# A change to a kernel

A Trainium2 kernel in raw Bass. Each change is traced through the code before it is run; then its result is given, and at the end why.

## The inputs

From the reference program:

~~~python
kernel_name = 'mk_flamingo_gated_d2_seqx_r4_698d0b'
~~~

The reference program's inputs, by name, type and shape:

~~~text
x: float32 [32, 112, 256]
ctx_768: float32 [32, 375, 192]
g_xattn: float32 [2]
g_ffn: float32 [2]
L0_xattn_Wq: float32 [256, 256]
L0_xattn_Wk: float32 [256, 192]
L0_xattn_Wv: float32 [256, 192]
L0_xattn_Wo: float32 [256, 256]
L0_xattn_bo: float32 [256]
L0_ffn_W: float32 [256, 256]
L0_ffn_b: float32 [256]
L0_ffn_lora_down: float32 [4, 100]
L0_ffn_lora_up: float32 [50, 4]
L0_ffn_down_aux: float32 [100, 256]
L0_ffn_up_aux: float32 [256, 50]
L1_xattn_Wq: float32 [256, 256]
L1_xattn_bq: float32 [256]
L1_xattn_Wk: float32 [192, 256]
L1_xattn_bk: float32 [256]
L1_xattn_Wv: float32 [192, 256]
L1_xattn_bv: float32 [256]
L1_ffn_W_qkv: float32 [256, 768]
L1_ffn_b_qkv: float32 [768]
L1_ffn_W_gate: float32 [256, 8]
L1_ffn_b_gate: float32 [8]
L1_ffn_W_experts: float32 [8, 256, 256]
L1_ffn_b_experts: float32 [8, 256]
~~~

## The kernel

This version passes the check below. Parts that the changes do not touch are left out, as marked.

~~~python
from contextlib import ExitStack
import concourse.bass as bass
from concourse import mybir
F32 = mybir.dt.float32
F16 = mybir.dt.float16
U32 = mybir.dt.uint32
ALU = mybir.AluOpType
ACT = mybir.ActivationFunctionType
AX = mybir.AxisListType
P = 128
SX = 16.0
SW = 256.0
SP = 1024.0
SZ = 4.0
EPS = 1e-5
DMA = 16
PEEL = 4
class Chain:
    def __init__(self, sem, steps, by=1):
        self.sem, self.steps, self.by = sem, steps.split(), by
    def after(self, step, b):
        return b * (self.by * len(self.steps)) + self.by * (self.steps.index(step) + 1)
def past(b):
    return not (isinstance(b, int) and b < 0)
def flamingo_kernel(nc, x, ctx_dup, consts, gates, bias_rows, w_lin, lora_downT, down_aux, lora_upT, up_auxT,
                    w_l1qT, w_l1kT, b_l1q, w_qk, w_vg, b_stack, w_exp, b_exp, out):
    NB, LQ, D = x.shape
    _, LKP, NKC, DUP = ctx_dup.shape
    LK = LKP * NKC
    KD = D // P
    H0, HD0 = 4, D // 4
    H1, HD1 = 16, D // 16
    E = w_exp.shape[2]
    NG = 4
    HG = H1 // NG
    with ExitStack() as ctx:
        def sb(name, shape, dt=F32):
            return ctx.enter_context(nc.sbuf_tensor(name, shape, dt))
        def pair(name, shape):
            return sb(name + "_hi", shape, F16), sb(name + "_lo", shape, F16)
        def chain(name, steps, by=1):
            return Chain(ctx.enter_context(nc.semaphore(name)), steps, by)
        def sem(name):
            return ctx.enter_context(nc.semaphore(name))
        bank = [ctx.enter_context(nc.psum_tensor(f"bank{n}", [P, 512], F32)) for n in range(8)]
# ... lines 46 to 54 left out
        gsc = sb("gsc", [LQ, 6])
# ... lines 56 to 70 left out
        wqk_hi, wqk_lo = pair("wqks", [P, KD, NQK])
        wvg_hi, wvg_lo = pair("wvgs", [P, KD, NVG])
# ... lines 73 to 76 left out
        b_A = stack[:, 0:D + 1]
        b_qk = stack[:, D + 1:D + 1 + NQK]
        b_vg = stack[:, D + 1 + NQK:NST]
# ... lines 80 to 87 stand in the diff
        def kvT0_lo(g): return kv[g][:, LK:2 * LK]
        def kvT1(g): return kv[g][:, 2 * LK:3 * LK]
        def kvn(g, part):
            o = 3 * LK + part * NKC * DUP
            return kv[g][0:LKP, o:o + NKC * DUP].rearrange("p (c d) -> p c d", c=NKC)
        k_hi, k_lo = pair("k", [P, KD, LK])
        v_hi, v_lo = pair("v", [LKP, NKC, H0, HD0 + 1])
        xin, xg = sb("xin", [LQ, D]), sb("xg", [LQ, D])
        x1, x1g = sb("x1", [LQ, D]), sb("x1g", [LQ, D])
        x2, x2g = sb("x2", [LQ, D]), sb("x2g", [LQ, D])
        x3, acc, xout = sb("x3", [LQ, D]), sb("acc", [LQ, D]), sb("xout", [LQ, D])
# ... lines 99 to 111 stand in the diff
        qc = sb("qc", [LQ, 1])
        mx1, mm1, nb1, rs1 = (sb(n, [LQ, 1]) for n in ("mx1", "mm1", "nb1", "rs1"))
        rr1, gr1 = sb("rr1", [LQ, 1]), sb("gr1", [LQ, 1])
        p1 = sb("p1", [LQ, LK])
        p1T_hi, p1T_lo = pair("p1T", [LKP, NKC, LQ])
        z_hi, z_lo = sb("z_hi", [P, KD, LQ], F16), sb("z_lo", [P, LQ], F16)
        q2_hi, q2_lo = pair("q2", [P, KD, LQ])
        k2_hi, k2_lo = pair("k2", [P, KD, 2, LQ])
        v2_hi, v2_lo = pair("v2", [LQ, H1, HD1 + 1])
        mg, ng, eg, sg = sb("mg", [LQ, 1]), sb("ng", [LQ, 1]), sb("eg", [LQ, E]), sb("sg", [LQ, 1])
        top, topi, topf = sb("top", [LQ, 8]), sb("topi", [LQ, 8], U32), sb("topf", [LQ, 2])
        pick0, pick1, comb = sb("pick0", [LQ, E]), sb("pick1", [LQ, E]), sb("comb", [LQ, E])
# ... lines 124 to 131 stand in the diff
            return 8 * c + [0, 1, 4, 5][r] + 2 * g
        loads = [sem(n) for n in ("consts_loaded", "linear_loaded", "lora_loaded", "layer1_loaded", "ffn1_loaded",
                                  "experts_loaded")]
        prep, prep_pe, prep_act, prep_pool = sem("prep_dve"), sem("prep_pe"), sem("prep_act"), sem("prep_pool")
        ctx_in = chain("ctx_in", "c", DMA)
        x_in = chain("x_in", "x", DMA)
        copyAB = chain("copyAB", "c", DMA)
        copyBC = chain("copyBC", "c", DMA)
        stored = chain("stored", "c", DMA)
        kvT = [chain(f"kvT{n}", "ps hi lo") for n in range(2)]
# ... lines 142 to 148 stand in the diff
        sc0 = [chain(f"sc0_{h}", "ps max negmax exp") for h in range(H0)]
        pt0 = [chain(f"pt0_{h}", "ps hi lo") for h in range(H0)]
        pv0 = chain("pv0", "ps recip norm")
        oTs = chain("oTs", "ps hi lo")
        wo_s = chain("wo_s", "ps x1")
        f0_s = chain("f0_s", "ps x2")
        qps = chain("qps", "ps hi lo c")
        sc1 = chain("sc1", "ps max max_c bias exp")
        rr1_s = chain("rr1_s", "recip gated")
        pt1 = chain("pt1", "ps hi lo")
        zs = chain("zs", "ps hi lo stack")
# ... lines 160 to 168 stand in the diff
        cb_s = chain("cb_s", "ps sum")
        fin = chain("fin", "sum")
        block = ctx.enter_context(nc.Block())
# ... lines 172 to 187 left out
                    sp.wait_ge(kvT[1].sem, kvT[1].after("ps", b - 1))
                if past(b - 1):
                    sp.wait_ge(kvn_split.sem, kvn_split.after("scaled", b - 1))
# ... lines 191 to 193 left out
                    sp.wait_ge(xg_s.sem, xg_s.after("sum", b - 1))
                if past(b - 1):
                    sp.wait_ge(ln[0].sem, ln[0].after("xn", b - 1))
# ... lines 197 to 214 left out
                        sp.wait_ge(zs.sem, zs.after("ps", b - 1))
# ... lines 216 to 218 left out
                    sp.wait_ge(kvT[1].sem, kvT[1].after("lo", a))
                    sp.wait_ge(kvn_split.sem, kvn_split.after("lo", a))
# ... lines 221 to 224 left out
                    sp.wait_ge(fin.sem, fin.after("sum", d))
# ... lines 226 to 237 left out
        def _(pe):
            mm = pe.matmul
            def group(o, terms):
                for n, (w, m) in enumerate(terms):
                    last = mm(o, w, m, start=(n == 0), stop=(n == len(terms) - 1))
                return last
            def three(wh, wl, mh, ml):
                return [(wh, mh), (wh, ml), (wl, mh)]
# ... lines 246 to 250 left out
            for c in range(KD):
                last = mm(bank[2][:, c * D:(c + 1) * D], t2[:, c * P:(c + 1) * P], uaT[:], start=True, stop=True)
            last.then_inc(prep_pe, 1)
            pe.wait_ge(loads[3], 3 * DMA)
            for m in range(KD):
# ... lines 256 to 262 stand in the diff
                if n == 0:
                    if past(a - 1):
                        pe.wait_ge(vproj[1].sem, vproj[1].after("lo", a - 1))
                else:
                    pe.wait_ge(kvT[0].sem, kvT[0].after("lo", a))
                for c in range(NKC):
                    last = pe.transpose(bank[0][:, c * LKP:(c + 1) * LKP], cin[:, c, n * P:(n + 1) * P],
                                        ident[0:LKP, 0:LKP])
                last.then_inc(kvT[n].sem, 1)
# ... lines 272 to 276 left out
            def project_k(m, a):
                if m == 0:
                    pe.wait_ge(kvT[1].sem, kvT[1].after("lo", a))
                else:
                    pe.wait_ge(kproj[0].sem, kproj[0].after("lo", a))
                group(bank[0][:, 0:LK], kv_terms(WK, slice(m * P, (m + 1) * P), slice(0, LK), True))\
                    .then_inc(kproj[m].sem, 1)
            def project_v(n, a):
                before = kproj[1] if n == 0 else vproj[0]
                pe.wait_ge(before.sem, before.after("lo", a))
                for k, c in enumerate([(0, 1), (2,)][n]):
                    last = group(bank[0][0:LKP, k * D:(k + 1) * D],
                                 kv_terms(WV, slice(0, D), slice(c * LKP, (c + 1) * LKP), False))
                last.then_inc(vproj[n].sem, 1)
            def norm_T(n, b, bk, free, step, fb):
                pe.wait_ge(ln[n].sem, ln[n].after("xn", b))
# ... lines 293 to 299 left out
                pe.wait_ge(xTs[0].sem, xTs[0].after("lo", b))
# ... lines 301 to 309 left out
            def scores0(h, b):
                pe.wait_ge(qs.sem, qs.after("lo", b))
                pe.wait_ge(kproj[1].sem, kproj[1].after("lo", b))
                if h == 0:
                    if past(b - 1):
                        pe.wait_ge(oTs.sem, oTs.after("lo", b - 1))
# ... lines 316 to 320 left out
            T_BANK = [2, 3, 4, 2]
            def probs0_T(h, b):
                pe.wait_ge(sc0[h].sem, sc0[h].after("exp", b))
                if h < 3:
                    pe.wait_ge(sc0[h + 1].sem, sc0[h + 1].after("exp", b))
                else:
                    pe.wait_ge(pt0[0].sem, pt0[0].after("lo", b))
                for c in range(NKC):
                    last = pe.transpose(bank[T_BANK[h]][0:LKP, c * LQ:(c + 1) * LQ], p0[:, h, c * LKP:(c + 1) * LKP],
                                        ident[0:LQ, 0:LQ])
                last.then_inc(pt0[h].sem, 1)
            def values0(b):
# ... lines 333 to 339 stand in the diff
                pe.wait_ge(pv0.sem, pv0.after("norm", b))
                pe.wait_ge(pt0[2].sem, pt0[2].after("lo", b))
                for c in range(KD):
                    last = pe.transpose(bank[4][:, c * LQ:(c + 1) * LQ], o0[:, c * P:(c + 1) * P], ident[0:LQ, 0:LQ])
                last.then_inc(oTs.sem, 1)
            def project_o(b):
                pe.wait_ge(oTs.sem, oTs.after("lo", b))
                group(bank[2][0:LQ, 0:D], [t for c in range(KD) for t in three(
                    oT_hi[:, c, :], oT_lo[:, c, :], lin_hi[:, WO, c, :], lin_lo[:, WO, c, :])]).then_inc(wo_s.sem, 1)
            def ffn0(c_):
                pe.wait_ge(xTs[1].sem, xTs[1].after("lo", c_))
# ... lines 351 to 353 left out
            def query_keys(c_):
                pe.wait_ge(xTs[2].sem, xTs[2].after("lo", c_))
# ... lines 356 to 363 left out
            def scores1(c_):
                pe.wait_ge(qps.sem, qps.after("c", c_))
                pe.wait_ge(copyBC.sem, copyBC.after("c", c_))
                group(bank[1][0:LQ, 0:LK],
                      [(qp_hi[:, 0, :], kvT0_hi(2)), (qp_hi[:, 0, :], kvT0_lo(2)), (qp_lo[:, 0, :], kvT0_hi(2)),
                       (qp_hi[:, 1, :], kvT1(2)), (qp_lo[:, 1, :], kvT1(2))]).then_inc(sc1.sem, 1)
            def probs1_T(c_):
                pe.wait_ge(sc1.sem, sc1.after("exp", c_))
                for c in range(NKC):
                    last = pe.transpose(bank[1][0:LKP, c * LQ:(c + 1) * LQ], p1[:, c * LKP:(c + 1) * LKP],
                                        ident[0:LQ, 0:LQ])
                last.then_inc(pt1.sem, 1)
            def sums1(c_):
                pe.wait_ge(pt1.sem, pt1.after("lo", c_))
                for m in range(KD):
                    cols = slice(m * P, (m + 1) * P)
                    last = group(bank[1][:, m * LQ:(m + 1) * LQ], [t for c in range(NKC) for t in three(
                        kvn(2, 0)[:, c, cols], kvn(2, 1)[:, c, cols], p1T_hi[:, c, :], p1T_lo[:, c, :])])
                last.then_inc(zs.sem, 1)
            def out1(c_):
                pe.wait_ge(zs.sem, zs.after("stack", c_))
                h, l = lin_hi[:, WV1], lin_lo[:, WV1]
                group(bank[1][0:LQ, 0:D], [(z_hi[:, 0, :], h[:, 0, :]), (z_hi[:, 0, :], l[:, 0, :]), (z_lo[:], h[:, 0, :]),
                                           (z_hi[:, 1, :], h[:, 1, :]), (z_hi[:, 1, :], l[:, 1, :])])\
                    .then_inc(o1_s.sem, 1)
            def project_qk(d):
                pe.wait_ge(xTs[3].sem, xTs[3].after("lo", d))
                if past(d - 1):
                    pe.wait_ge(cb_s.sem, cb_s.after("sum", d - 1))
# ... lines 393 to 400 left out
                    pe.wait_ge(moe[NG - 1].sem, moe[NG - 1].after("odd", d - 1))
# ... lines 402 to 418 left out
            def experts(j, d):
# ... lines 420 to 422 left out
                    pe.wait_ge(moe[j - 1].sem, moe[j - 1].after("odd", d))
# ... lines 424 to 428 left out
            def probs2_T(j, d):
                pe.wait_ge(sc2[1].sem, sc2[1].after("exp", d))
                if j >= 2:
                    pe.wait_ge(pt2[j - 2].sem, pt2[j - 2].after("lo", d))
                for s in range(HG):
                    last = pe.transpose(bank[5 + j % 2][0:LQ, s * LQ:(s + 1) * LQ], p2[:, HG * j + s, :],
                                        ident[0:LQ, 0:LQ])
                last.then_inc(pt2[j].sem, 1)
            def values2(d):
                pe.wait_ge(pt2[3].sem, pt2[3].after("lo", d))
# ... lines 439 to 445 stand in the diff
                pe.wait_ge(gate_s.sem, gate_s.after("bias", d))
                pe.transpose(bank[6][0:E, 0:LQ], cgb[:], ident[0:LQ, 0:LQ]).then_inc(cT_s.sem, 1)
            def expert_bias(d):
                pe.wait_ge(cT_s.sem, cT_s.after("copy", d))
# ... lines 450 to 499 stand in the diff
        def _(act):
            act.wait_ge(loads[0], 3 * DMA)
            act.activation(th[:], gate_in[:], ACT.Tanh).then_inc(prep_act, 1)
            def hi(ch, step, b, dst, src, scale, free, fstep, fb):
                act.wait_ge(ch.sem, ch.after(step, b))
                if past(fb):
                    act.wait_ge(free.sem, free.after(fstep, fb))
                act.activation(dst, src, ACT.Copy, scale=scale).then_inc(ch.sem, 1)
            def cols(n, k, w, rows=P):
                return bank[n][0:rows, 0:k * w].rearrange("p (k w) -> p k w", k=k)
# ... lines 510 to 513 left out
            def k_hi_part(m, a):
                hi(kproj[m], "ps", a, k_hi[:, m, :], bank[0][:, 0:LK], 1 / SW, sc0[3], "ps", a - 1)
            def v_hi_part(n, a):
                cs = [slice(0, 2), slice(2, 3)][n]
                k = cs.stop - cs.start
                act.wait_ge(vproj[n].sem, vproj[n].after("ps", a))
                if past(a - 1):
                    act.wait_ge(pv0.sem, pv0.after("ps", a - 1))
                act.activation(v_hi[:, cs, :, 0:HD0], cols(0, k, D, LKP).rearrange("p c (h e) -> p c h e", h=H0),
                               ACT.Copy, scale=1 / SW).then_inc(vproj[n].sem, 1)
            def exp0(h, b):
                act.wait_ge(sc0[h].sem, sc0[h].after("negmax", b))
                if past(b - 1):
                    act.wait_ge(pt0[h].sem, pt0[h].after("ps", b - 1))
# ... lines 528 to 534 stand in the diff
                    act.wait_ge(pt1.sem, pt1.after("ps", c - 1))
                if past(c - 1):
                    act.wait_ge(rr1_s.sem, rr1_s.after("recip", c - 1))
                act.activation(p1[:], bank[1][0:LQ, 0:LK], ACT.Exp, bias=nb1[:], scale=SX ** -2, accum_out=rs1[:])\
                    .then_inc(sc1.sem, 1)
            def qk_hi(d):
                hi(qk_s, "ps", d, q2_hi[:], cols(6, 2, LQ), 1 / SW, sc2[1], "ps", d - 1)
                for s in range(2):
                    last = act.activation(k2_hi[:, :, s, :], bank[6][:, 2 * LQ:4 * LQ].rearrange("p (k w) -> p k w", k=2),
                                          ACT.Identity, scale=parity[:, s:s + 1])
                last.then_inc(qk_s.sem, 1)
            def v2_hi_part(d):
                act.wait_ge(vg_s.sem, vg_s.after("ps", d))
                if past(d - 1):
                    act.wait_ge(pv2.sem, pv2.after("ps", d - 1))
                act.activation(v2_hi[:, :, 0:HD1], bank[7][0:LQ, 0:D].rearrange("p (h e) -> p h e", h=H1), ACT.Copy,
                               scale=1 / SW).then_inc(vg_s.sem, 1)
            def gate_exp(d):
                act.wait_ge(vg_s.sem, vg_s.after("negmax", d))
                if past(d - 1):
                    act.wait_ge(gate_s.sem, gate_s.after("recip", d - 1))
                act.activation(eg[:], bank[7][0:LQ, D:D + E], ACT.Exp, bias=ng[:], scale=1 / (SX * SW), accum_out=sg[:])\
                    .then_inc(vg_s.sem, 1)
            def exp2(c, d):
                act.wait_ge(sc2[c].sem, sc2[c].after("negmax", d))
                for j in (2 * c, 2 * c + 1):
                    if past(d - 1):
                        act.wait_ge(pt2[j].sem, pt2[j].after("ps", d - 1))
                for s in range(8):
# ... lines 564 to 606 stand in the diff
            ts, stt, tt = dve.tensor_scalar, dve.scalar_tensor_tensor, dve.tensor_tensor
            done = [0]
            def prepared(ins):
# ... lines 610 to 612 left out
            def split_w(dh, dl, src, scale=SW):
                prepared(ts(dh, src, scale, None, ALU.mult))
                prepared(stt(dl, src, scale, dh, ALU.mult, ALU.subtract))
# ... lines 616 to 636 left out
            prepared(dve.memset(v_hi[:, :, :, HD0:HD0 + 1], 1.0))
            prepared(dve.memset(v_lo[:, :, :, HD0:HD0 + 1], 0.0))
            prepared(dve.memset(v2_hi[:, :, HD1:HD1 + 1], 1.0))
            prepared(dve.memset(v2_lo[:, :, HD1:HD1 + 1], 0.0))
            prepared(dve.memset(ones16[:], SX))
            dve.wait_ge(prep_act, 1)
            for n, s in enumerate((1 / (SX * SW), 1 / (SX * SW), 1 / (SZ * SW), 1 / (SX * SW), 1.0, 1 / SX)):
                prepared(ts(gsc[:, n:n + 1], th[:, min(n, 3):min(n, 3) + 1], s, None, ALU.mult))
# ... lines 645 to 651 stand in the diff
                dve.wait_ge(ch.sem, ch.after("hi", b))
                if past(fb):
                    dve.wait_ge(free.sem, free.after(fstep, fb))
                stt(dst, src, scale, dst_hi, ALU.mult, ALU.subtract).then_inc(ch.sem, 1)
            def stats(n, src, ready, step, b):
                dve.wait_ge(ready.sem, ready.after(step, b))
                if past(b - 1):
                    dve.wait_ge(ln[n].sem, ln[n].after("mean_var", b - 1))
                dve.bn_stats(ln_st[n][:], src[:]).then_inc(ln[n].sem, 1)
            def mean_var(n, b):
                dve.wait_ge(ln[n].sem, ln[n].after("stats", b))
                dve.nop(nofuse=True)
                dve.bn_aggr(ln_mv[n][:], ln_st[n][:]).then_inc(ln[n].sem, 1)
            def ctxT_lo(n, a):
# ... lines 666 to 672 left out
            def v_lo_part(n, a):
                cs = [slice(0, 2), slice(2, 3)][n]
                k = cs.stop - cs.start
                dve.wait_ge(vproj[n].sem, vproj[n].after("hi", a))
                if past(a - 1):
                    dve.wait_ge(pv0.sem, pv0.after("ps", a - 1))
                for m, c in enumerate(range(cs.start, cs.stop)):
                    last = stt(v_lo[:, c, :, 0:HD0],
# ... lines 681 to 683 left out
            def max0(h, b):
                dve.wait_ge(sc0[h].sem, sc0[h].after("ps", b))
                if past(b - 1):
                    dve.wait_ge(sc0[h].sem, sc0[h].after("negmax", b - 1))
                dve.tensor_reduce(mx0[:, h:h + 1], bank[[4, 2, 3, 4][h]][0:LQ, 0:LK], AX.X, ALU.max)\
                    .then_inc(sc0[h].sem, 1)
            def negmax0(h, b):
                dve.wait_ge(sc0[h].sem, sc0[h].after("max", b))
                if past(b - 1):
# ... lines 693 to 699 stand in the diff
                dve.reciprocal(rec0[:].rearrange("p (h o) -> p h o", o=1), pv[:, :, HD0:HD0 + 1]).then_inc(pv0.sem, 1)
                dve.wait_ge(pv0.sem, pv0.after("recip", b))
                if past(b - 1):
                    dve.wait_ge(oTs.sem, oTs.after("ps", b - 1))
                tt(o0[:].rearrange("p (h e) -> p h e", h=H0), pv[:, :, 0:HD0],
                   rec0[:].rearrange("p (h o) -> p h o", o=1).broadcast_to([LQ, H0, HD0]), ALU.mult)\
                    .then_inc(pv0.sem, 1)
            def residual(ch, step, b, dst, bk, gate, base, base_s, frees):
                dve.wait_ge(ch.sem, ch.after("ps", b))
                dve.wait_ge(base_s.sem, base_s.after("sum", b))
# ... lines 710 to 713 left out
            def query_const(c):
                dve.wait_ge(qps.sem, qps.after("lo", c))
                if past(c - 1):
                    dve.wait_ge(sc1.sem, sc1.after("bias", c - 1))
                ts(qc[:], bank[1][0:LQ, KD * LQ:KD * LQ + 1], 1 / (SX * SW), None, ALU.mult).then_inc(qps.sem, 1)
            def max1(c):
                dve.wait_ge(sc1.sem, sc1.after("ps", c))
# ... lines 721 to 733 left out
                dve.wait_ge(rr1_s.sem, rr1_s.after("recip", c))
                if past(c - 1):
                    dve.wait_ge(o1_s.sem, o1_s.after("x3", c - 1))
# ... lines 737 to 739 left out
                dve.wait_ge(zs.sem, zs.after("hi", c))
                if past(c - 1):
                    dve.wait_ge(o1_s.sem, o1_s.after("ps", c - 1))
# ... lines 743 to 745 left out
            def out1_sum(c):
                dve.wait_ge(rr1_s.sem, rr1_s.after("gated", c))
                residual(o1_s, "x3", c, x3, 1, gr1[:, 0:1], x2g, x2g_s, [(ln[3], "xn"), (acc_s, "sum")])
# ... lines 749 to 751 left out
                    dve.wait_ge(sc2[1].sem, sc2[1].after("ps", d - 1))
# ... lines 753 to 760 left out
                    dve.wait_ge(pv2.sem, pv2.after("ps", d - 1))
# ... lines 762 to 770 left out
            def gate_top2(d):
                dve.wait_ge(vg_s.sem, vg_s.after("exp", d))
                if past(d - 1):
                    dve.wait_ge(gate_s.sem, gate_s.after("pick1", d - 1))
                dve.nop(nofuse=True)
                dve.max(top[:], eg[:]).then_inc(gate_s.sem, 1)
                dve.wait_ge(gate_s.sem, gate_s.after("top", d))
                dve.nop(nofuse=True)
                dve.max_index(topi[:], top[:], eg[:]).then_inc(gate_s.sem, 1)
                dve.wait_ge(gate_s.sem, gate_s.after("index", d))
                dve.tensor_copy(topf[:], topi[:, 0:2]).then_inc(gate_s.sem, 1)
                dve.wait_ge(gate_s.sem, gate_s.after("indexf", d))
                if past(d - 1):
                    dve.wait_ge(gate_s.sem, gate_s.after("comb", d - 1))
                ts(pick0[:], iota, topf[:, 0:1], top[:, 0:1], ALU.is_equal, ALU.mult).then_inc(gate_s.sem, 1)
# ... lines 786 to 798 stand in the diff
            def max2(c, d):
                dve.wait_ge(sc2[c].sem, sc2[c].after("ps", d))
                if past(d - 1):
                    dve.wait_ge(sc2[c].sem, sc2[c].after("negmax", d - 1))
                for n in range(2):
                    o = 8 * c + 4 * n
                    dve.tensor_reduce(mx2[:, o:o + 4], cols(5 + n, 4, LQ, LQ), AX.X, ALU.max).then_inc(sc2[c].sem, 1)
                dve.wait_ge(sc2[c].sem, sc2[c].after("max_b", d))
                if past(d - 1):
# ... lines 808 to 829 stand in the diff
                dve.reciprocal(rec2[:].rearrange("p (h o) -> p h o", o=1), pv[:, :, HD1:HD1 + 1]).then_inc(pv2.sem, 1)
                dve.wait_ge(pv2.sem, pv2.after("recip", d))
                if past(d - 1):
                    dve.wait_ge(fin.sem, fin.after("sum", d - 1))
# ... lines 834 to 914 stand in the diff
                pool.nop(nofuse=True)
                pool.tensor_scalar(ln_ve[n][:], ln_mv[n][:, 1:2], EPS, None, ALU.add).then_inc(ln[n].sem, 1)
# ... lines 917 to 927 stand in the diff
                    pool.wait_ge(free.sem, free.after(fstep, b - 1))
                pool.tensor_tensor(dst[:], src[:], gbrow[:, n, :], ALU.add).then_inc(ch.sem, 1)
            def split_ctx(a):
                pool.wait_ge(ctx_in.sem, ctx_in.after("c", a))
# ... lines 932 to 961 stand in the diff
def kernel(x, ctx_768, g_xattn, g_ffn, L0_xattn_Wq, L0_xattn_Wk, L0_xattn_Wv, L0_xattn_Wo, L0_xattn_bo, L0_ffn_W,
           L0_ffn_b, L0_ffn_lora_down, L0_ffn_lora_up, L0_ffn_down_aux, L0_ffn_up_aux, L1_xattn_Wq, L1_xattn_bq,
# ... lines 964 to 969 left out
    B, LQ, D = x.shape
    LK, DK = ctx_768.shape[1:]
# ... lines 972 to 979 left out
    E = L1_ffn_W_gate.shape[1]
# ... lines 981 to 1017 left out
~~~

## The check

Each version is built for the chip and then run in the instruction-level simulator with its race detector on. The run must end, and the outputs must be finite and agree with the reference within bounds. A version can fail by a data race, a semaphore race, a deadlock, NaN or inf, wrong values, a read of memory that it has not written, or a refusal by the build. The simulator fills memory that was never written with NaN and refuses most reads of bytes that still belong to an earlier tile. The race detector takes semaphore waits and drains, with what follows from them, as order. Queue order serves between TensorE's matmuls and transposes, except in the row-tile case below; on another engine it does not order a compute instruction's write after an earlier compute instruction's read, whatever the distance. It also counts as data races, when nothing orders them, two engines on one PSUM bank and 32-partition quadrant, reads included; two matmuls from different row tiles of one tiling mode into one bank and quadrant; and two Pool instructions in which different Q7 cores both read or both write the same 16 partitions, the cores being counted from each operand's start partition. A wait on an engine's compute instruction covers its earlier compute instructions. Most reads of SBUF or PSUM bytes last written under another tensor's name are refused, padding included.

## Change 1, to the kernel above

~~~diff
--- before.py
+++ after.py
@@ -80,8 +80,8 @@
         wex = sb("wex", [P, KD, E, D])
         wex_hi, wex_lo = pair("wexs", [P, KD, E, D])
         bex = sb("bex", [E, D])
+        cinS = sb("cinS", [LKP, NKC, DUP])
         cin = sb("cin", [LKP, NKC, DUP])
-        cinS = sb("cinS", [LKP, NKC, DUP])
         NKV = 3 * LK + 2 * NKC * DUP
         kv = [sb(f"kv{g}", [P, NKV], F16) for g in "ABC"]
         def kvT0_hi(g): return kv[g][:, 0:LK]
@@ -99,13 +99,14 @@
         ln_st = [sb(f"ln{n}_st", [LQ, 6]) for n in range(4)]
         ln_mv = [sb(f"ln{n}_mv", [LQ, 2]) for n in range(4)]
         ln_ve = [sb(f"ln{n}_ve", [LQ, 1]) for n in range(4)]
+        ln_sh = [sb(f"ln{n}_sh", [LQ, 1]) for n in range(4)]
         ln_rs = [sb(f"ln{n}_rs", [LQ, 1]) for n in range(4)]
         xn = [sb(f"xn{n}", [LQ, D]) for n in range(4)]
         xT = [pair(f"xT{n}", [P, KD, LQ]) for n in range(4)]
         q_hi, q_lo = pair("q", [P, KD, LQ])
         mx0, nb0 = sb("mx0", [LQ, H0]), sb("nb0", [LQ, H0])
         p0 = sb("p0", [LQ, H0, LK])
-        p0T_hi, p0T_lo = pair("p0T", [LKP, H0, NKC, LQ])
+        p0T_hi, p0T_lo = pair("p0T", [LKP, H0, NKC, P])
         rec0, o0 = sb("rec0", [LQ, H0]), sb("o0", [LQ, D])
         oT_hi, oT_lo = pair("oT", [P, KD, LQ])
         qp_hi, qp_lo = pair("qp", [P, KD, LQ])
@@ -124,8 +125,9 @@
         rsg, cgS, cgb, cT = sb("rsg", [LQ, 1]), sb("cgS", [LQ, E]), sb("cgb", [LQ, E]), sb("cT", [E, LQ])
         mx2, nb2 = sb("mx2", [LQ, H1]), sb("nb2", [LQ, H1])
         p2 = sb("p2", [LQ, H1, LQ])
-        p2T_hi, p2T_lo = pair("p2T", [LQ, H1, LQ])
+        p2T_hi, p2T_lo = pair("p2T", [LQ, H1, P])
         rec2, o2 = sb("rec2", [LQ, H1]), sb("o2", [LQ, D])
+        part = sb("part", [LQ, E, D])
         def slot_head(s):
             c, r = divmod(s, 8)
             g, r = divmod(r, 4)
@@ -142,7 +144,7 @@
         kvn_split = chain("kvn_split", "scaled hi lo")
         kproj = [chain(f"kproj{n}", "ps hi lo") for n in range(2)]
         vproj = [chain(f"vproj{n}", "ps hi lo") for n in range(2)]
-        ln = [chain(f"ln{n}", "stats mean_var var_eps rstd xn") for n in range(4)]
+        ln = [chain(f"ln{n}", "stats mean_var var_eps rstd shift xn") for n in range(4)]
         xTs = [chain(f"xT{n}s", "ps hi lo") for n in range(4)]
         xg_s, x1g_s, x2g_s, acc_s = (chain(n, "sum") for n in ("xg_s", "x1g_s", "x2g_s", "acc_s"))
         qs = chain("qs", "ps hi lo")
@@ -160,9 +162,10 @@
         o1_s = chain("o1_s", "ps x3")
         qk_s = chain("qk_s", "ps qhi khi qlo klo")
         vg_s = chain("vg_s", "ps vhi vlo max negmax exp")
-        gate_s = chain("gate_s", "top index indexf pick0 pick1 comb recip scaled bias")
+        gate_s = chain("gate_s", "top index indexf pick0 pick1 comb recip bias scaled")
         sc2 = [chain(f"sc2_{c}", "half ps max_a max_b negmax exp") for c in range(2)]
         moe = [chain(f"moe{j}", "ps even odd") for j in range(NG)]
+        moe_sum = [chain(f"moe_sum{j}", "even odd") for j in range(NG)]
         pt2 = [chain(f"pt2_{j}", "ps hi lo") for j in range(NG)]
         pv2 = chain("pv2", "ps recip norm")
         cT_s = chain("cT_s", "ps copy")
@@ -256,7 +259,7 @@
                 group(bank[3 + m][:, 0:D + 1], [(l1q[:, c, m * P:(m + 1) * P], l1k[:, c, :]) for c in range(KD)])
             group(bank[5][0:2, 0:D + 1], [(l1b[:, c, :], l1k[:, c, :]) for c in range(KD)]).then_inc(prep_pe, 1)
             pe.wait_ge(prep, PREP)
-            pe.wait_ge(prep_pool, 3)
+            pe.wait_ge(prep_pool, 7)
             pe.wait_ge(loads[0], 3 * DMA)
             def ctxT(n, a):
                 pe.wait_ge(ctx_in.sem, ctx_in.after("c", a))
@@ -333,7 +336,7 @@
                 pe.wait_ge(pt0[3].sem, pt0[3].after("lo", b))
                 pe.wait_ge(vproj[1].sem, vproj[1].after("lo", b))
                 for h in range(H0):
-                    last = group(bank[3][0:LQ, h * (HD0 + 1):(h + 1) * (HD0 + 1)], [t for c in range(NKC) for t in three(
+                    last = group(bank[3][:, h * (HD0 + 1):(h + 1) * (HD0 + 1)], [t for c in range(NKC) for t in three(
                         p0T_hi[:, h, c, :], p0T_lo[:, h, c, :], v_hi[:, c, h, :], v_lo[:, c, h, :])])
                 last.then_inc(pv0.sem, 1)
             def out0_T(b):
@@ -439,7 +442,7 @@
                 W = HD1 + 1
                 for s in range(H1):
                     h = slot_head(s)
-                    last = group(bank[5][0:LQ, h * W:(h + 1) * W],
+                    last = group(bank[5][:, h * W:(h + 1) * W],
                                  three(p2T_hi[:, s, :], p2T_lo[:, s, :], v2_hi[:, h, :], v2_lo[:, h, :]))
                 last.then_inc(pv2.sem, 1)
             def combine_T(d):
@@ -450,50 +453,50 @@
                 mm(bank[6][0:LQ, 0:D], cT[:], bex[:], start=True, stop=True).then_inc(cb_s.sem, 1)
             def body(a, b, c, d):
                 A, B, C, DD = (v is not None for v in (a, b, c, d))
-                if B: norm_T(0, b, 2, wo_s, "x1", b - 1)
                 if C: norm_T(1, c, 1, o1_s, "x3", c - 1)
                 if DD: norm_T(3, d, 5, pv2, "norm", d - 1)
-                if B: project_q(b)
+                if B: norm_T(0, b, 2, wo_s, "x1", b - 1)
+                if B: project_k(0, b)
                 if C: ffn0(c)
                 if DD: project_qk(d)
+                if B: project_k(1, b)
+                if B: project_q(b)
                 if DD: project_vg(d)
+                if B: project_v(0, b)
+                if C: norm_T(2, c, 1, f0_s, "x2", c)
                 if B: scores0(0, b)
                 if B: scores0(1, b)
+                if B: project_v(1, b)
+                if C: query_keys(c)
+                if DD: scores2(0, 0, d)
+                if B: scores0(2, b)
+                if DD: scores2(0, 1, d)
                 if A: ctxT(0, a)
-                if DD: scores2(0, 0, d)
-                if C: norm_T(2, c, 1, f0_s, "x2", c)
-                if DD: scores2(0, 1, d)
-                if B: scores0(2, b)
+                if B: scores0(3, b)
+                if C: scores1(c)
+                if DD: experts(0, d)
+                if B: probs0_T(0, b)
+                if B: probs0_T(1, b)
                 if A: ctxT(1, a)
-                if DD: experts(0, d)
-                if B: scores0(3, b)
-                if C: query_keys(c)
-                if B: probs0_T(0, b)
                 if DD: scores2(1, 0, d)
-                if A: project_k(0, a)
+                if C: probs1_T(c)
                 if DD: scores2(1, 1, d)
-                if B: probs0_T(1, b)
-                if C: scores1(c)
+                if B: probs0_T(2, b)
+                if B: probs0_T(3, b)
                 if DD: experts(1, d)
-                if A: project_k(1, a)
-                if B: probs0_T(2, b)
+                if C: sums1(c)
+                if B: values0(b)
                 if DD: probs2_T(0, d)
-                if B: probs0_T(3, b)
                 if DD: probs2_T(1, d)
-                if C: probs1_T(c)
+                if C: out1(c)
+                if B: out0_T(b)
                 if DD: experts(2, d)
-                if B: values0(b)
-                if A: project_v(0, a)
+                if B: project_o(b)
                 if DD: probs2_T(2, d)
-                if C: sums1(c)
                 if DD: probs2_T(3, d)
-                if A: project_v(1, a)
-                if B: out0_T(b)
                 if DD: experts(3, d)
-                if C: out1(c)
-                if B: project_o(b)
+                if DD: combine_T(d)
                 if DD: values2(d)
-                if DD: combine_T(d)
                 if DD: expert_bias(d)
             iterations(pe, body)
         @block.scalar
@@ -528,7 +531,7 @@
                 act.activation(p0[:, h, :], bank[[4, 2, 3, 4][h]][0:LQ, 0:LK], ACT.Exp, bias=nb0[:, h:h + 1],
                                scale=HD0 ** -0.5 / SX ** 2).then_inc(sc0[h].sem, 1)
             def probs0_hi(h, b):
-                hi(pt0[h], "ps", b, p0T_hi[:, h], cols([2, 3, 4, 2][h], NKC, LQ, LKP), SP, pv0, "ps", b - 1)
+                hi(pt0[h], "ps", b, p0T_hi[:, h, :, 0:LQ], cols([2, 3, 4, 2][h], NKC, LQ, LKP), SP, pv0, "ps", b - 1)
             def exp1(c):
                 act.wait_ge(sc1.sem, sc1.after("bias", c))
                 if past(c - 1):
@@ -564,43 +567,56 @@
                     last = act.activation(p2[:, 8 * c + s, :], bank[5 + s // 4][0:LQ, s % 4 * LQ:(s % 4 + 1) * LQ],
                                           ACT.Exp, bias=nb2[:, 8 * c + s:8 * c + s + 1], scale=HD1 ** -0.5 / SX ** 2)
                 last.then_inc(sc2[c].sem, 1)
+            def weigh_experts(j, d):
+                act.wait_ge(moe[j].sem, moe[j].after("ps", d))
+                act.wait_ge(gate_s.sem, gate_s.after("scaled", d))
+                for n in range(2):
+                    e = 2 * j + n
+                    if past(d - 1):
+                        act.wait_ge(moe_sum[j].sem, moe_sum[j].after("odd", d - 1))
+                    act.activation(part[:, e, :], bank[7][0:LQ, n * D:(n + 1) * D], ACT.Identity, scale=cgS[:, e:e + 1])\
+                        .then_inc(moe[j].sem, 1)
             def probs2_hi(j, d):
-                hi(pt2[j], "ps", d, p2T_hi[:, HG * j:HG * j + HG], cols(5 + j % 2, HG, LQ, LQ), SP, pv2, "ps", d - 1)
+                hi(pt2[j], "ps", d, p2T_hi[:, HG * j:HG * j + HG, 0:LQ], cols(5 + j % 2, HG, LQ, LQ), SP, pv2, "ps", d - 1)
             def body(a, b, c, d):
                 A, B, C, DD = (v is not None for v in (a, b, c, d))
-                if B: hi(xTs[0], "ps", b, xT[0][0][:], cols(2, KD, LQ), SX, qs, "ps", b - 1)
                 if C: hi(xTs[1], "ps", c, xT[1][0][:], cols(1, KD, LQ), SX, f0_s, "ps", c - 1)
                 if DD: hi(xTs[3], "ps", d, xT[3][0][:], cols(5, KD, LQ), SX, moe[NG - 1], "ps", d - 1)
+                if B: hi(xTs[0], "ps", b, xT[0][0][:], cols(2, KD, LQ), SX, qs, "ps", b - 1)
+                if B: k_hi_part(0, b)
+                if DD: qk_hi(d)
+                if B: k_hi_part(1, b)
                 if B: hi(qs, "ps", b, q_hi[:], cols(3, KD, LQ), 1 / SW, sc0[3], "ps", b - 1)
-                if DD: qk_hi(d)
                 if DD: v2_hi_part(d)
+                if B: v_hi_part(0, b)
+                if C: hi(xTs[2], "ps", c, xT[2][0][:], cols(1, KD, LQ), SX, qps, "ps", c - 1)
+                if DD: gate_exp(d)
                 if B: exp0(0, b)
                 if B: exp0(1, b)
-                if DD: gate_exp(d)
+                if B: v_hi_part(1, b)
+                if C: hi(qps, "ps", c, qp_hi[:], cols(1, KD, LQ), 1 / SW, sc1, "ps", c - 1)
+                if B: exp0(2, b)
                 if A: ctxT_hi(0, a)
                 if DD: exp2(0, d)
-                if C: hi(xTs[2], "ps", c, xT[2][0][:], cols(1, KD, LQ), SX, qps, "ps", c - 1)
+                if B: exp0(3, b)
+                if DD: weigh_experts(0, d)
+                if C: exp1(c)
+                if B: probs0_hi(0, b)
+                if B: probs0_hi(1, b)
                 if A: ctxT_hi(1, a)
-                if B: exp0(2, b)
-                if B: exp0(3, b)
-                if C: hi(qps, "ps", c, qp_hi[:], cols(1, KD, LQ), 1 / SW, sc1, "ps", c - 1)
-                if B: probs0_hi(0, b)
-                if A: k_hi_part(0, a)
+                if C: hi(pt1, "ps", c, p1T_hi[:], cols(1, NKC, LQ, LKP), SP, zs, "ps", c - 1)
+                if B: probs0_hi(2, b)
+                if B: probs0_hi(3, b)
                 if DD: exp2(1, d)
-                if B: probs0_hi(1, b)
-                if C: exp1(c)
-                if A: k_hi_part(1, a)
-                if B: probs0_hi(2, b)
+                if C: hi(zs, "ps", c, z_hi[:], cols(1, KD, LQ), SZ / (SX * SP), o1_s, "ps", c - 1)
+                if DD: weigh_experts(1, d)
                 if DD: probs2_hi(0, d)
-                if B: probs0_hi(3, b)
                 if DD: probs2_hi(1, d)
-                if C: hi(pt1, "ps", c, p1T_hi[:], cols(1, NKC, LQ, LKP), SP, zs, "ps", c - 1)
-                if A: v_hi_part(0, a)
+                if B: hi(oTs, "ps", b, oT_hi[:], cols(4, KD, LQ), 1.0, wo_s, "ps", b - 1)
+                if DD: weigh_experts(2, d)
                 if DD: probs2_hi(2, d)
-                if C: hi(zs, "ps", c, z_hi[:], cols(1, KD, LQ), SZ / (SX * SP), o1_s, "ps", c - 1)
                 if DD: probs2_hi(3, d)
-                if A: v_hi_part(1, a)
-                if B: hi(oTs, "ps", b, oT_hi[:], cols(4, KD, LQ), 1.0, wo_s, "ps", b - 1)
+                if DD: weigh_experts(3, d)
             iterations(act, body)
         @block.vector
         def _(dve):
@@ -645,7 +661,7 @@
             for n in range(3):
                 prepared(ts(gbrow[:, n, :], brow[:, n, :], th[:, n:n + 1], None, ALU.mult))
             assert done[0] == PREP, done[0]
-            dve.wait_ge(prep_pool, 3)
+            dve.wait_ge(prep_pool, 7)
             def cols(n, k, w, rows=P):
                 return bank[n][0:rows, 0:k * w].rearrange("p (k w) -> p k w", k=k)
             def lo(ch, b, dst, src, scale, dst_hi, free, fstep, fb):
@@ -693,7 +709,8 @@
                     dve.wait_ge(sc0[h].sem, sc0[h].after("exp", b - 1))
                 ts(nb0[:, h:h + 1], mx0[:, h:h + 1], -(HD0 ** -0.5) / SX ** 2, None, ALU.mult).then_inc(sc0[h].sem, 1)
             def probs0_lo(h, b):
-                lo(pt0[h], b, p0T_lo[:, h], cols([2, 3, 4, 2][h], NKC, LQ, LKP), SP, p0T_hi[:, h], pv0, "ps", b - 1)
+                lo(pt0[h], b, p0T_lo[:, h, :, 0:LQ], cols([2, 3, 4, 2][h], NKC, LQ, LKP), SP, p0T_hi[:, h, :, 0:LQ], pv0,
+                   "ps", b - 1)
             def norm0(b):
                 pv = cols(3, H0, HD0 + 1, LQ)
                 dve.wait_ge(pv0.sem, pv0.after("ps", b))
@@ -786,13 +803,14 @@
                 ts(pick1[:], iota, topf[:, 1:2], top[:, 1:2], ALU.is_equal, ALU.mult).then_inc(gate_s.sem, 1)
                 dve.wait_ge(gate_s.sem, gate_s.after("pick1", d))
                 if past(d - 1):
-                    dve.wait_ge(gate_s.sem, gate_s.after("bias", d - 1))
+                    dve.wait_ge(gate_s.sem, gate_s.after("scaled", d - 1))
                 tt(comb[:], pick0[:], pick1[:], ALU.add).then_inc(gate_s.sem, 1)
                 dve.reciprocal(rsg[:], sg[:]).then_inc(gate_s.sem, 1)
                 dve.wait_ge(gate_s.sem, gate_s.after("recip", d))
                 if past(d - 1):
                     dve.wait_ge(moe[NG - 1].sem, moe[NG - 1].after("odd", d - 1))
-                ts(cgS[:], comb[:], rsg[:], gsc[:, 3:4], ALU.mult, ALU.mult).then_inc(gate_s.sem, 1)
+                ts(cgS[:], cgb[:], 1 / (SX * SW), None, ALU.mult).then_inc(gate_s.sem, 1)
+                dve.wait_ge(gate_s.sem, gate_s.after("bias", d))
                 if past(d - 1):
                     dve.wait_ge(cT_s.sem, cT_s.after("ps", d - 1))
                 ts(cgb[:], comb[:], rsg[:], gsc[:, 4:5], ALU.mult, ALU.mult).then_inc(gate_s.sem, 1)
@@ -808,22 +826,9 @@
                     dve.wait_ge(sc2[c].sem, sc2[c].after("exp", d - 1))
                 ts(nb2[:, 8 * c:8 * c + 8], mx2[:, 8 * c:8 * c + 8], -(HD1 ** -0.5) / SX ** 2, None, ALU.mult)\
                     .then_inc(sc2[c].sem, 1)
-            def add_experts(j, d):
-                dve.wait_ge(moe[j].sem, moe[j].after("ps", d))
-                dve.wait_ge(gate_s.sem, gate_s.after("bias", d))
-                if j == 0:
-                    dve.wait_ge(acc_s.sem, acc_s.after("sum", d))
-                else:
-                    dve.wait_ge(moe[j - 1].sem, moe[j - 1].after("odd", d))
-                for n, step in enumerate(("even", "odd")):
-                    if n:
-                        dve.wait_ge(moe[j].sem, moe[j].after("even", d))
-                    e = 2 * j + n
-                    stt(acc[:], bank[7][0:LQ, n * D:(n + 1) * D], cgS[:, e:e + 1], acc[:], ALU.mult, ALU.add)\
-                        .then_inc(moe[j].sem, 1)
             def probs2_lo(j, d):
-                lo(pt2[j], d, p2T_lo[:, HG * j:HG * j + HG], cols(5 + j % 2, HG, LQ, LQ), SP, p2T_hi[:, HG * j:HG * j + HG],
-                   pv2, "ps", d - 1)
+                r = slice(HG * j, HG * j + HG)
+                lo(pt2[j], d, p2T_lo[:, r, 0:LQ], cols(5 + j % 2, HG, LQ, LQ), SP, p2T_hi[:, r, 0:LQ], pv2, "ps", d - 1)
             def norm2(d):
                 pv = cols(5, H1, HD1 + 1, LQ)
                 dve.wait_ge(pv2.sem, pv2.after("ps", d))
@@ -834,81 +839,76 @@
                 tt(o2[:].rearrange("p (h e) -> p h e", h=H1), pv[:, :, 0:HD1],
                    rec2[:].rearrange("p (h o) -> p h o", o=1).broadcast_to([LQ, H1, HD1]), ALU.mult)\
                     .then_inc(pv2.sem, 1)
-            def finish(d):
+            def combine_copy(d):
                 dve.wait_ge(cT_s.sem, cT_s.after("ps", d))
                 dve.tensor_copy(cT[:], bank[6][0:E, 0:LQ]).then_inc(cT_s.sem, 1)
+            def add_bias2(d):
                 dve.wait_ge(cb_s.sem, cb_s.after("ps", d))
-                dve.wait_ge(moe[NG - 1].sem, moe[NG - 1].after("odd", d))
-                tt(acc[:], bank[6][0:LQ, 0:D], acc[:], ALU.add).then_inc(cb_s.sem, 1)
-                dve.wait_ge(cb_s.sem, cb_s.after("sum", d))
                 dve.wait_ge(pv2.sem, pv2.after("norm", d))
-                if past(d - 1):
-                    dve.wait_ge(stored.sem, stored.after("c", d - 1))
-                stt(xout[:], o2[:], gsc[:, 5:6], acc[:], ALU.mult, ALU.add).then_inc(fin.sem, 1)
+                stt(o2[:], o2[:], gsc[:, 5:6], bank[6][0:LQ, 0:D], ALU.mult, ALU.add).then_inc(cb_s.sem, 1)
             def body(a, b, c, d):
                 A, B, C, DD = (v is not None for v in (a, b, c, d))
-                if C: stats(1, x1, wo_s, "x1", c)
-                if DD: stats(3, x3, o1_s, "x3", d)
-                if C: mean_var(1, c)
-                if DD: mean_var(3, d)
-                if B: lo(xTs[0], b, xT[0][1][:], cols(2, KD, LQ), SX, xT[0][0][:], qs, "ps", b - 1)
                 if C: lo(xTs[1], c, xT[1][1][:], cols(1, KD, LQ), SX, xT[1][0][:], f0_s, "ps", c - 1)
                 if DD: lo(xTs[3], d, xT[3][1][:], cols(5, KD, LQ), SX, xT[3][0][:], moe[NG - 1], "ps", d - 1)
-                if B: lo(qs, b, q_lo[:], cols(3, KD, LQ), 1 / SW, q_hi[:], sc0[3], "ps", b - 1)
+                if B: lo(xTs[0], b, xT[0][1][:], cols(2, KD, LQ), SX, xT[0][0][:], qs, "ps", b - 1)
+                if B: lo(kproj[0], b, k_lo[:, 0, :], bank[0][:, 0:LK], 1 / SW, k_hi[:, 0, :], sc0[3], "ps", b - 1)
                 if C: residual(f0_s, "x2", c, x2, 1, gsc[:, 1:2], x1g, x1g_s, [(ln[2], "xn"), (x2g_s, "sum")])
                 if C: stats(2, x2, f0_s, "x2", c)
+                if C: mean_var(2, c)
                 if DD: qk_lo(d)
-                if C: mean_var(2, c)
+                if B: lo(kproj[1], b, k_lo[:, 1, :], bank[0][:, 0:LK], 1 / SW, k_hi[:, 1, :], sc0[3], "ps", b - 1)
+                if B: lo(qs, b, q_lo[:], cols(3, KD, LQ), 1 / SW, q_hi[:], sc0[3], "ps", b - 1)
                 if DD: v2_lo_part(d)
+                if B: v_lo_part(0, b)
+                if C: lo(xTs[2], c, xT[2][1][:], cols(1, KD, LQ), SX, xT[2][0][:], qps, "ps", c - 1)
                 if B: max0(0, b)
+                if B: negmax0(0, b)
                 if B: max0(1, b)
-                if B: negmax0(0, b)
                 if B: negmax0(1, b)
-                if A: ctxT_lo(0, a)
-                if DD: max2(0, d)
+                if B: v_lo_part(1, b)
                 if DD: gate_top2(d)
-                if C: lo(xTs[2], c, xT[2][1][:], cols(1, KD, LQ), SX, xT[2][0][:], qps, "ps", c - 1)
+                if C: lo(qps, c, qp_lo[:], cols(1, KD, LQ), 1 / SW, qp_hi[:], sc1, "ps", c - 1)
+                if C: query_const(c)
                 if B: max0(2, b)
                 if B: negmax0(2, b)
-                if A: ctxT_lo(1, a)
-                if DD: add_experts(0, d)
+                if DD: max2(0, d)
+                if A: ctxT_lo(0, a)
                 if B: max0(3, b)
                 if B: negmax0(3, b)
-                if C: lo(qps, c, qp_lo[:], cols(1, KD, LQ), 1 / SW, qp_hi[:], sc1, "ps", c - 1)
-                if C: query_const(c)
+                if C: max1(c)
                 if B: probs0_lo(0, b)
+                if B: probs0_lo(1, b)
+                if A: ctxT_lo(1, a)
                 if DD: max2(1, d)
-                if A: lo(kproj[0], a, k_lo[:, 0, :], bank[0][:, 0:LK], 1 / SW, k_hi[:, 0, :], sc0[3], "ps", a - 1)
-                if B: probs0_lo(1, b)
-                if C: max1(c)
-                if DD: add_experts(1, d)
-                if A: lo(kproj[1], a, k_lo[:, 1, :], bank[0][:, 0:LK], 1 / SW, k_hi[:, 1, :], sc0[3], "ps", a - 1)
-                if A: stats(0, xin, x_in, "x", a)
-                if B: probs0_lo(2, b)
-                if A: mean_var(0, a)
-                if DD: probs2_lo(0, d)
-                if B: probs0_lo(3, b)
-                if DD: probs2_lo(1, d)
                 if C: recip1(c)
                 if C: lo(pt1, c, p1T_lo[:], cols(1, NKC, LQ, LKP), SP, p1T_hi[:], zs, "ps", c - 1)
-                if DD: add_experts(2, d)
+                if B: probs0_lo(2, b)
+                if B: probs0_lo(3, b)
+                if A: stats(0, xin, x_in, "x", a)
+                if C: z_parts(c)
+                if A: mean_var(0, a)
                 if B: norm0(b)
-                if A: v_lo_part(0, a)
+                if DD: probs2_lo(0, d)
+                if DD: probs2_lo(1, d)
+                if B: lo(oTs, b, oT_lo[:], cols(4, KD, LQ), 1.0, oT_hi[:], wo_s, "ps", b - 1)
+                if C: out1_sum(c)
+                if C: stats(3, x3, o1_s, "x3", c)
+                if C: mean_var(3, c)
+                if B: residual(wo_s, "x1", b, x1, 2, gsc[:, 0:1], xg, xg_s, [(ln[1], "xn"), (x1g_s, "sum")])
+                if B: stats(1, x1, wo_s, "x1", b)
                 if DD: probs2_lo(2, d)
-                if C: z_parts(c)
+                if B: mean_var(1, b)
                 if DD: probs2_lo(3, d)
-                if A: v_lo_part(1, a)
-                if B: lo(oTs, b, oT_lo[:], cols(4, KD, LQ), 1.0, oT_hi[:], wo_s, "ps", b - 1)
-                if DD: add_experts(3, d)
-                if C: out1_sum(c)
-                if B: residual(wo_s, "x1", b, x1, 2, gsc[:, 0:1], xg, xg_s, [(ln[1], "xn"), (x1g_s, "sum")])
+                if DD: combine_copy(d)
                 if DD: norm2(d)
-                if DD: finish(d)
+                if DD: add_bias2(d)
             iterations(dve, body)
         @block.gpsimd
         def _(pool):
             for g in range(3):
                 pool.memset(kv[g][:], 0.0).then_inc(prep_pool, 1)
+            for t in (p0T_hi, p0T_lo, p2T_hi, p2T_lo):
+                pool.memset(t[:], 0.0).then_inc(prep_pool, 1)
             pool.wait_ge(prep, PREP)
             def normalise(n, src, b):
                 pool.wait_ge(ln[n].sem, ln[n].after("mean_var", b))
@@ -917,11 +917,12 @@
                 pool.wait_ge(ln[n].sem, ln[n].after("var_eps", b))
                 pool.tensor_tensor(ln_rs[n][:], ln_ve[n][:], minus_half, ALU.pow).then_inc(ln[n].sem, 1)
                 pool.wait_ge(ln[n].sem, ln[n].after("rstd", b))
+                pool.tensor_tensor(ln_sh[n][:], ln_mv[n][:, 0:1], ln_rs[n][:], ALU.mult).then_inc(ln[n].sem, 1)
+                pool.wait_ge(ln[n].sem, ln[n].after("shift", b))
                 if past(b - 1):
                     pool.wait_ge(xTs[n].sem, xTs[n].after("ps", b - 1))
                 pool.nop(nofuse=True)
-                pool.tensor_scalar(xn[n][:], src[:], ln_mv[n][:, 0:1], ln_rs[n][:], ALU.subtract, ALU.mult)\
-                    .then_inc(ln[n].sem, 1)
+                pool.tensor_scalar(xn[n][:], src[:], ln_rs[n][:], ln_sh[n][:], ALU.mult, ALU.subtract).then_inc(ln[n].sem, 1)
             def add_bias(dst, src, n, ch, b, ready, step, free, fstep):
                 pool.wait_ge(ready.sem, ready.after(step, b))
                 if past(b - 1):
@@ -932,30 +933,48 @@
                 if past(a - 1):
                     pool.wait_ge(kvn_split.sem, kvn_split.after("lo", a - 1))
                 pool.nop(nofuse=True)
-                pool.tensor_scalar(cinS[:], cin[:], SX, None, ALU.mult).then_inc(kvn_split.sem, 1)
+                pool.tensor_scalar(cinS[:], cin[:], SX, 0.0, ALU.mult, ALU.add).then_inc(kvn_split.sem, 1)
                 pool.wait_ge(kvn_split.sem, kvn_split.after("scaled", a))
                 if past(a - 1):
                     pool.wait_ge(copyAB.sem, copyAB.after("c", a - 1))
                 pool.nop(nofuse=True)
-                pool.tensor_scalar(kvn(0, 0), cinS[:], 1.0, None, ALU.mult).then_inc(kvn_split.sem, 1)
+                pool.tensor_scalar(kvn(0, 0), cinS[:], 1.0, 0.0, ALU.mult, ALU.add).then_inc(kvn_split.sem, 1)
                 pool.wait_ge(kvn_split.sem, kvn_split.after("hi", a))
                 pool.tensor_tensor(kvn(0, 1), cinS[:], kvn(0, 0), ALU.subtract).then_inc(kvn_split.sem, 1)
+            def start_sum(d):
+                pool.wait_ge(o1_s.sem, o1_s.after("x3", d))
+                pool.nop(nofuse=True)
+                pool.tensor_scalar(acc[:], x3[:], 1.0, 0.0, ALU.mult, ALU.add).then_inc(acc_s.sem, 1)
+            def add_experts(j, d):
+                before = acc_s if j == 0 else moe_sum[j - 1]
+                pool.wait_ge(before.sem, before.after("sum" if j == 0 else "odd", d))
+                for n, step in enumerate(("even", "odd")):
+                    if n:
+                        pool.wait_ge(moe_sum[j].sem, moe_sum[j].after("even", d))
+                    pool.wait_ge(moe[j].sem, moe[j].after(step, d))
+                    pool.tensor_tensor(acc[:], part[:, 2 * j + n, :], acc[:], ALU.add).then_inc(moe_sum[j].sem, 1)
+            def finish(d):
+                pool.wait_ge(cb_s.sem, cb_s.after("sum", d))
+                pool.wait_ge(moe_sum[NG - 1].sem, moe_sum[NG - 1].after("odd", d))
+                if past(d - 1):
+                    pool.wait_ge(stored.sem, stored.after("c", d - 1))
+                pool.tensor_tensor(xout[:], o2[:], acc[:], ALU.add).then_inc(fin.sem, 1)
             def body(a, b, c, d):
                 A, B, C, DD = (v is not None for v in (a, b, c, d))
                 if C: normalise(1, x1, c)
                 if DD: normalise(3, x3, d)
-                if DD:
-                    if past(d - 1):
-                        pool.wait_ge(fin.sem, fin.after("sum", d - 1))
-                    pool.wait_ge(o1_s.sem, o1_s.after("x3", d))
-                    pool.nop(nofuse=True)
-                    pool.tensor_scalar(acc[:], x3[:], 1.0, None, ALU.mult).then_inc(acc_s.sem, 1)
+                if DD: start_sum(d)
                 if C: add_bias(x1g, x1, 1, x1g_s, c, wo_s, "x1", f0_s, "x2")
                 if B: add_bias(xg, xin, 0, xg_s, b, x_in, "x", wo_s, "x1")
                 if C: normalise(2, x2, c)
+                if C: add_bias(x2g, x2, 2, x2g_s, c, f0_s, "x2", o1_s, "x3")
+                if DD: add_experts(0, d)
+                if A: normalise(0, xin, a)
                 if A: split_ctx(a)
-                if C: add_bias(x2g, x2, 2, x2g_s, c, f0_s, "x2", o1_s, "x3")
-                if A: normalise(0, xin, a)
+                if DD: add_experts(1, d)
+                if DD: add_experts(2, d)
+                if DD: add_experts(3, d)
+                if DD: finish(d)
             iterations(pool, body)
 PREP = 33
 _OUT = ((32, 112, 256), "float32")
~~~

### Trace

1. The diff in order.
- `cinS` and `cin` swap allocation order.
- `ln_sh` tiles are added. `p0T` and `p2T` are widened to a last dimension of P, and `part` is added.
- `ln` gains the step "shift", `gate_s` swaps "scaled" and "bias", and `moe_sum` chains are added.
- PE and DVE wait for `prep_pool` 7. `values0` and `values2` write all 128 rows of banks 3 and 5.
- The PE, ACT, DVE and Pool bodies are reordered; K and V projections move from stage A to stage B, and `combine_T` goes ahead of `values2`.
- ACT gains `weigh_experts` (bank 7 to `part`). The p0T and p2T splits write columns 0:LQ.
- DVE changes the sources of `cgS`, loses `add_experts`, and splits `finish` into `combine_copy` and `add_bias2`.
- Pool gains four memsets, the shift product, `start_sum`, `add_experts` and `finish`.

2. Padding of the widened weights. `values0` now takes 128 stationary columns, of which ACT and DVE write only 0:LQ. Are the others written? `for t in (p0T_hi, p0T_lo, p2T_hi, p2T_lo): pool.memset(t[:], 0.0)` covers all of them under their own names. Three kv memsets plus four make 7, equal to `pe.wait_ge(prep_pool, 7)` and to the DVE wait. ACT has no printed direct wait, but its writes follow PE's `pt0` and `pt2` "ps" increments, which come after PE's wait. The count and the bytes agree.

3. Layer norm. `ln_sh = mean * rstd` waits for "rstd"; xn then waits for "shift" and computes `src*rstd - mean*rstd`, the same value as before. Steps and increments are both six: stats, mean_var, var_eps, rstd, shift, xn. The overwrite of `ln_sh` on a later trip follows the wait for `ln` "mean_var" of that trip, and the stats of that trip follow the previous trip's sequence. Algebra and count hold.

4. Gate chain, the declared order being "… comb recip bias scaled". The increments are top 1, index 2, indexf 3, pick0 4, pick1 5, comb 6, recip 7, bias 8, scaled 9. The code after `wait_ge(gate_s.after("recip", d))` reads, in order: `ts(cgS[:], cgb[:], 1 / (SX * SW), None, ALU.mult).then_inc(gate_s.sem, 1)`, then `dve.wait_ge(gate_s.sem, gate_s.after("bias", d))`, then `ts(cgb[:], comb[:], rsg[:], gsc[:, 4:5], …).then_inc(gate_s.sem, 1)`. So the eighth increment comes from the `cgS` instruction, and the ninth from the `cgb` instruction. The names are exchanged with respect to the work.

5. Who writes `cgb` before that read at d = 0? Its only printed writer is the `ts(cgb[:], …)` two statements later. `PREP` stays 33, and the printed preparation holds no write of `cgb`; the left-out preparation lines are not changed by the diff, and the earlier kernel overwrote `cgb` fully before its one reader, `combine_T`. The printed lines therefore show `cgS` reading [LQ, E] bytes that nothing has written. The simulator holds NaN there, so `cgS` would also become NaN, then `part` through `scale=cgS[:, e:e + 1]`, then `acc` and `xout`.

6. Middle trip, d = 1. The read of `cgb` would find iteration 0's combine weights, so batch 0's gates would scale batch 1's experts: wrong values as well. No hang comes of it, since the wait for 8 is met by the `cgS` instruction. `weigh_experts` waits for "scaled" (9), after both.

7. Does `combine_T` race with the late `cgb` write? It waits only for "bias" (8), now given by `cgS`. However, `experts(3, d)` waits for `moe[2]` "odd", which ACT increments after waiting for "scaled". PE issues `combine_T` after that wait, so the write is ordered before the read through ACT.

8. Bank 6 under `combine_T`. `probs2_T(3)` writes `bank[5 + 3 % 2]`, bank 6, read by `probs2_hi(3)` on ACT and `probs2_lo(3)` on DVE. Formerly `values2`, with `pe.wait_ge(pt2[3].sem, pt2[3].after("lo", d))`, preceded `combine_T`. Now `combine_T` comes first, and its own wait is only on `gate_s`. Its wait through `moe[2]` "odd" reaches ACT's `weigh_experts(2)`, ahead of both `probs2_hi(2)` and `probs2_hi(3)`. In the printed lines nothing orders the transpose into bank 6 after those reads; part of `experts` is left out. The Trainium skill's PSUM page states that two engines on one bank and quadrant at once is an error. This is a second fault, probably real, met later in the same stage.

9. New operands. `part` is written by ACT from PSUM with a [LQ, 1] scale, and Pool reads only SBUF (`part`, `acc`, `o2`), which respects the PSUM page's rule that GpSimd cannot touch PSUM. `add_bias2` on DVE has one PSUM input. The `part` overwrite waits for `moe_sum[j]` "odd" of d-1. Pool's `add_experts` waits for `moe[j]` of each step. These operands are legal and ordered.

10. Removed waits. The old Pool wait for `fin` "sum" of d-1 before `acc` is rewritten is gone, and `finish` is now a Pool `tensor_tensor` reading `acc` at the end of the body. `start_sum(d)` waits only for `o1_s` "x3", of which `residual` waits for `acc_s`, not for `fin`. The operands start alike, so each Q7 core keeps to its own partitions; whether another printed wait closes this (`norm_T(3)` does not) is not clear, and it would show only from d = 1.

11. K and V projection in stage B. `project_k(0, b)` waits for `kvT[1]` "lo" of b, made on an earlier trip, and `ctxT(0, a)` waits for `vproj[1]` "lo" of a-1, issued earlier in the same trip. No cycle appears; the guards of `ctxT_hi` are left out.

12. Ranking. The read in step 5 is certain at the first DD trip and precedes the bank 6 conflict in step 8, since `weigh_experts` must wait for the gate. The NaN and the stale weights are its consequences. The forecast is a refusal at the unwritten `cgb`, with NaN on the way as the nearest alternative name and the data race next.

Verdict before the run: it reads memory that it has not written, or goes out of bounds (chance of passing: 3 in 100).

### Result

The version read memory that it had not written, or went out of bounds.

~~~text
RuntimeError: Attempt to read data for sbuf tensor cgb (id: 133) accessed memory that's uninitialized
~~~

## Trying a fix

Steps 4 and 5 found it: the message's uninitialized `cgb` is the source of the eighth gate increment. A repair writes `cgb` as "bias", waits, then derives `cgS` as "scaled". Step 8's bank 6 gap gets a wait for `pt2[3]` "lo" in `combine_T`.

~~~diff
--- before.py
+++ after.py
@@ -448,4 +448,5 @@
             def combine_T(d):
                 pe.wait_ge(gate_s.sem, gate_s.after("bias", d))
+                pe.wait_ge(pt2[3].sem, pt2[3].after("lo", d))
                 pe.transpose(bank[6][0:E, 0:LQ], cgb[:], ident[0:LQ, 0:LQ]).then_inc(cT_s.sem, 1)
             def expert_bias(d):
@@ -809,10 +810,10 @@
                 dve.wait_ge(gate_s.sem, gate_s.after("recip", d))
                 if past(d - 1):
+                    dve.wait_ge(cT_s.sem, cT_s.after("ps", d - 1))
+                ts(cgb[:], comb[:], rsg[:], gsc[:, 4:5], ALU.mult, ALU.mult).then_inc(gate_s.sem, 1)
+                dve.wait_ge(gate_s.sem, gate_s.after("bias", d))
+                if past(d - 1):
                     dve.wait_ge(moe[NG - 1].sem, moe[NG - 1].after("odd", d - 1))
                 ts(cgS[:], cgb[:], 1 / (SX * SW), None, ALU.mult).then_inc(gate_s.sem, 1)
-                dve.wait_ge(gate_s.sem, gate_s.after("bias", d))
-                if past(d - 1):
-                    dve.wait_ge(cT_s.sem, cT_s.after("ps", d - 1))
-                ts(cgb[:], comb[:], rsg[:], gsc[:, 4:5], ALU.mult, ALU.mult).then_inc(gate_s.sem, 1)
             def max2(c, d):
                 dve.wait_ge(sc2[c].sem, sc2[c].after("ps", d))
~~~

`cgb` is written from this trip's `comb` before `cgS` reads it, and the gate chain still has nine increments. Each overwrite keeps its guard. The added wait on PE comes after `probs2_T(3, d)`, and both split halves precede `combine_copy`, so no cycle arises from the printed order. The remaining risk is a fault in the reordered stages, whose guards are partly left out; a pass is the likelier result. Chance of passing: 86 in 100.

The patched version passed the check.

The pass confirms that `cgb` is now written before `cgS` reads it; the patched version was not run on a chip. The exchange cures the fault. The `combine_T` wait was not tested alone, and its need rests partly on left-out lines of `experts`. It keeps the new PE order but gives up any start of that transpose before `pt2[3]` "lo". Moving `values2` back ahead of `combine_T` would supply the same wait.

## Why change 1 failed

The rule comes from the check and the message: no read of unwritten memory. The kernel before had `cgS` read `comb`, `rsg` and `gsc[:, 3:4]`, so its place ahead of `cgb` was harmless.

On a chip (not run) the code settles the harm. The first batch would scale its experts by whatever bytes lie in `cgb`, and each later batch by the weights of the batch before.

The trace in hindsight. The forecast was right. Steps 4 and 5 decided it. Step 5 leaned on left-out preparation lines; the message settles that none of them writes `cgb`.

Step 8's bank 6 fault is supported by the printed lines, though part of `experts` is left out, and no run reached it unpatched. The patched version closes it with a wait for `pt2[3]` "lo" in `combine_T`.

Step 10 left a doubt that printed code closes. `normalise(3, x3, d)` precedes `start_sum(d)` on Pool and waits for Pool's own "var_eps" of that trip; such a wait covers earlier Pool instructions, `finish(d - 1)` included. The patched version keeps this.

To carry over. When a value is rederived from a sibling buffer and the step names are swapped, check that the statements were swapped too: the new source must be written, and that write covered by a wait or an explicit drain, before the first read.
